# A change to a kernel

A Trainium2 kernel in raw Bass. Each change is traced through the code before it is run; then its result is given, and at the end why.

## The inputs

The reference program's inputs, by name, type and shape:

~~~text
x: float32 [2, 2048, 512]
ctx_2048: float32 [2, 154, 1024]
L0_attn_Wqkv: float32 [512, 1536]
L0_attn_bqkv: float32 [1536]
L0_attn_Wproj: float32 [512, 512]
L0_attn_bproj: float32 [512]
L0_attn_mapping: int32 [2048]
L0_xattn_Wq: float32 [512, 1024]
L0_xattn_Wkv: float32 [1024, 2048]
L0_xattn_null_kv: float32 [2, 64]
L0_xattn_Wout: float32 [1024, 512]
L0_xattn_ln_scale: float32 [512]
L0_xattn_ln_bias: float32 [512]
L0_ffn_Wr: float32 [512, 8]
L0_ffn_br: float32 [8]
L0_ffn_W1: float32 [8, 512, 512]
L0_ffn_b1: float32 [8, 512]
L0_ffn_W2: float32 [8, 512, 512]
L0_ffn_b2: float32 [8, 512]
~~~

## The kernel

This version passes the check below. Parts that the changes do not touch are left out, as marked.

~~~python
import concourse.bass as bass
from concourse import mybir
from concourse.alu_op_type import AluOpType as ALU
from contextlib import ExitStack
F32 = mybir.dt.float32
F32R = mybir.dt.float32r
I32 = mybir.dt.int32
ACT = mybir.ActivationFunctionType
AX = mybir.AxisListType
P = 128
B, M, D = 2, 2048, 512
T = B * M
NT = T // P
G = 4
NG = NT // G
KD = D // P
# ... lines 17 to 21 left out
EPS1 = 1e-5
# ... lines 23 to 33 left out
BURSTS = ((0, 3), (3, 6), (6, 8))
NS = len(BURSTS)
# ... lines 36 to 40 left out
def need(eng, sem, value):
    if not isinstance(value, int) or value > 0:
        eng.wait_ge(sem, value)
# ... lines 44 to 54 left out
def decoder_kernel(nc, x, ctx, wqkv, bqkv, wproj, bproj, mapping, wq2, wkv2, null_kv, wout, ln_scale, ln_bias,
                   wr, br, w1, b1, w2, b2, out):
# ... lines 57 to 64 left out
    with ExitStack() as keep:
# ... lines 66 to 114 left out
        with nc.Block() as block:
# ... lines 116 to 140 left out
            with ExitStack() as st:
                cross_attention(nc, block, sem, lambda *a: sb(*a, stack=st), tail, banks, x1_tiles, out_tiles, slots_dram, slot_tiles,
                                w1, w2, ident, upper, ones, minus_half, rev, token_int, token_f, lns_b, lnb_b,
                                br_b, wr_sb, k2, v2_main, v2_rest, early, big_h, big_l, tiles, turned_h, turned_l, wide, rows)
        release_sems()
        with ExitStack() as st:
            experts(nc, sem, lambda *a: sb(*a, stack=st), bank, slot_tiles, out_rows, w1, b1, w2, b2, ident,
                    big_h, big_l, tiles, turned_h, turned_l, wide, rows)
def setup(nc, block, sem, sb, bank, x_rows, ctx, wqkv, bqkv, wproj, bproj, mapping, wkv2, null_kv, ln_scale, ln_bias, wr, br,
# ... lines 150 to 220 left out
    def _(sp):
# ... lines 222 to 258 left out
        with nc.allow_non_contiguous_dma(reason="32 bytes of a row"):
# ... lines 260 to 316 left out
    def _(act):
# ... lines 318 to 343 left out
        for n in range(NC):
            split(n + 1)
            for c in range(HB if n < KB else 3):
                act.wait_ge(kv_done, m + 1)
                src = bank[2 + m % 3]
                if n < KB:
                    main, rest = (0, P) if c == 0 else (REM + 1, 0)
                    act.activation(k2[:, :, HB * n + c, main:main + P],
                                   src[:, 0:2 * P].rearrange("p (b k) -> p b k", b=B), ACT.Copy, scale=SCALE2)
                    act.activation(k2[:, :, HB * n + c, rest:rest + REM],
                                   src[:, 2 * P:2 * P + 64].rearrange("p (b k) -> p b k", b=B)[:, :, 0:REM],
                                   ACT.Copy, scale=SCALE2).then_inc(kv_evac, 1)
# ... lines 356 to 367 left out
        for c, place in ((0, LC), (1, REM)):
            act.activation(k2[:, :, c::2, place:place + 1],
                           null_k[:, 0:1].rearrange("p (a b c) -> p a b c", a=1, b=1)
                           .to_broadcast([P, B, KI // 2, 1]), ACT.Copy, scale=SCALE2)
# ... lines 372 to 389 left out
    def _(dve):
# ... lines 391 to 416 left out
        def norm(b):
# ... lines 418 to 426 left out
            dve.tensor_scalar(var_eps[:, :], mv[:, :, 1], EPS1, None, ALU.add).then_inc(xk_eps, 1)
# ... lines 428 to 590 left out
def self_attention(nc, block, sem, retire, sb, late, banks, x_rows, x_tiles, x1_tiles, ident, head_mask, minus_half, bproj_b, wq_h, wq_l,
# ... lines 592 to 606 left out
    top = sb("a_top", [P, 2, 2 * KD])
# ... lines 608 to 612 left out
    names = ("stats_done aggr_done eps_done rstd_done normed "
             "x_turned x_high x_low q_done q_evac k_ready v_ready s_done s_top s_shifted s_exp a_done sum_done "
# ... lines 615 to 626 left out
    def there(i):
        return 0 <= i < NG
    def tiled(n):
        return 0 <= n < NT
# ... lines 631 to 641 left out
    def _(sp):
# ... lines 643 to 674 left out
        for t in range(G):
            sp.wait_ge(x1_stored[t], 16 * NG)
    @block.gpsimd
    def _(pool):
        def segment(n, j):
            return pool.value_load(seg_tab[0:1, bass.ds(2 * n + j, 1)], min_val=0, max_val=B * NSEG - 1)
        def values(n):
            hold(pool, s["a_done"], n - 1)
            for j in range(2):
                g = segment(n, j)
                ins = pool.tensor_copy(v_seg[:, 2 * (n % 2) + j:2 * (n % 2) + j + 1, :], v1[:, bass.ds(g, 1), :])
            ins.then_inc(s["v_ready"], 1)
        def keys(n):
            hold(pool, s["s_done"], n - 1)
# ... lines 689 to 704 left out
        def step(i, t, n):
            if tiled(n + 1) and n >= 0:
                values(n + 1)
            if tiled(n + 2) and n >= 0:
                keys(n + 2)
            if t and i < NG:
# ... lines 711 to 735 left out
        values(0)
        pool.wait_ge(late["biases_loaded"], 16 * 6)
        for i in range(NG):
# ... lines 739 to 743 left out
    def _(act):
        def expo(n):
            act.wait_ge(s["s_shifted"], n + 1)
            act.activation(prob[:, n % 2, :], prob[:, n % 2, :], ACT.Exp, scale=SCALE1).then_inc(s["s_exp"], 1)
        def q_copy(i, c):
            act.wait_ge(s["q_done"], KD * i + c + 1)
            if i == NG:
# ... lines 751 to 782 left out
        def step(i, t, n):
            if t == 0:
                xt_copy(i + 1, 0)
                xt_copy(i + 1, 1)
                if tiled(n):
                    expo(n)
                xt_copy(i + 1, 2)
                xt_copy(i + 1, 3)
            elif i + 1 < NG:
# ... lines 792 to 795 left out
            if t == 3:
                q_copy(i + 1, 5 if i + 1 == NG else 3)
            if t in (1, 2) and tiled(n):
                expo(n + 1)
            if tiled(n):
                recip_copy(n)
            if t == 0 and tiled(n):
                expo(n + 1)
# ... lines 804 to 832 left out
        for i in range(NG):
# ... lines 834 to 837 left out
        q_copy(NG, 6)
        wo_split(1)
        first_expo(1)
        q_copy(NG, 7)
# ... lines 842 to 844 left out
    def _(dve):
        def row_stats(m):
# ... lines 847 to 855 left out
            dve.tensor_scalar(var_eps[:, k:k + 1], mv[:, k, 1:2], EPS1, None, ALU.add).then_inc(s["eps_done"], 1)
# ... lines 857 to 861 left out
        def shift(n):
            s3 = s_banks.rearrange("p h (j q) -> p h j q", q=BLK)
            dve.wait_ge(s["s_done"], n + 1)
            dve.tensor_reduce(top[:, n % 2, :].rearrange("p (h j) -> p h j", j=2), s3, AX.X, ALU.max)\
                .then_inc(s["s_top"], 1)
            dve.wait_ge(s["s_top"], n + 1)
            dve.tensor_tensor(prob[:, n % 2, :].rearrange("p (h j q) -> p h j q", j=2, q=BLK), s3,
                              top[:, n % 2, :].rearrange("p (h j q) -> p h j q", j=2, q=1)
# ... lines 870 to 1005 left out
        for i in range(NG):
# ... lines 1007 to 1010 left out
        dve.wait_ge(s["q_done"], KD * NG)
# ... lines 1012 to 1021 left out
    def _(pe):
# ... lines 1023 to 1029 left out
        def queries(i, c):
            pe.wait_ge(s["x_low"], G * (i + 1))
            need(pe, s["q_evac"], KD * i + c - 1)
            if i == NG:
                pe.wait_ge(s["w_low"], len(SPLIT_AT))
            for k in range(KD):
                last = product(pe, q_bank[c % 2][:, :],
                               [a[:, k, c * P:(c + 1) * P] for a in ((big_h, big_l) if i == NG else (wq_h, wq_l))],
                               [a[:, k, :] for a in (xt_h, xt_l)], k == 0, k == KD - 1)
            last.then_inc(s["q_done"], 1)
        def scores(n, mixed_before):
            i, t = n // G, n % G
            pe.wait_ge(s["q_evac"], KD * (i + 1))
            hold(pe, s["k_ready"], n + 1)
            hold(pe, s["s_shifted"], n)
            hold(pe, s["a_norm"], mixed_before)
            for j in range(2):
                for c in range(KD):
                    for h in range(4):
                        heads, keys = slice(32 * h, 32 * h + 32), slice(32 * c, 32 * c + 32)
                        last = pe.matmul(s_banks[keys, h, BLK * j:BLK * (j + 1)],
                                         k_seg[heads, 2 * (n % 2) + j, c, :],
                                         qt[heads, i % 2, c, t * P + BLK * j:t * P + BLK * (j + 1)],
                                         start=True, stop=True)
            last.then_inc(s["s_done"], 1)
# ... lines 1055 to 1067 left out
        def values(n, shifted_before):
            hold(pe, s["v_ready"], n + 1)
            hold(pe, s["s_exp"], n + 1)
            hold(pe, s["a_norm"], n)
            hold(pe, s["s_shifted"], shifted_before)
            for j in range(2):
                for h in range(4):
                    for c in range(KD):
                        heads, keys = slice(32 * h, 32 * h + 32), slice(32 * c, 32 * c + 32)
                        o = h * P + BLK * j
                        last = pe.matmul(a_banks[heads, c, BLK * j:BLK * (j + 1)],
                                         v_seg[keys, 2 * (n % 2) + j, heads], prob[keys, n % 2, o:o + BLK],
                                         start=True, stop=True)
            last.then_inc(s["a_done"], 1)
# ... lines 1082 to 1088 left out
        def first_scores(b):
# ... lines 1090 to 1094 left out
            pe.wait_ge(s["q_evac"], KD * NG + end)
# ... lines 1096 to 1101 left out
        def first(i, n):
# ... lines 1103 to 1109 left out
            if tiled(n):
                scores(n + 1, n)
            turn_x(i + 1, 3)
            if tiled(n):
                spread_recip(n)
                values(n, n + 2)
            queries(i + 1, 0)
        def middle(i, t, n):
            if tiled(n):
                sums(n)
                scores(n + 1, n)
                project(n - 1)
                spread_recip(n)
                values(n, n + 2)
            if i + 1 < NG:
# ... lines 1125 to 1128 left out
        def last(i, n):
            if tiled(n):
                sums(n)
            queries(i + 1, 5 if i + 1 == NG else 3)
            if tiled(n):
                spread_recip(n)
                values(n, n + 1)
                project(n - 1)
            if tiled(n + 1):
                scores(n + 1, n + 1)
# ... lines 1139 to 1168 left out
        scores(0, 0)
        for i in range(NG):
# ... lines 1171 to 1176 left out
        queries(NG, 6)
        first_scores(1)
        queries(NG, 7)
# ... lines 1180 to 1182 left out
def cross_attention(nc, block, sem, sb, late, banks, x1_tiles, out_tiles, slots_dram, slot_tiles, w1, w2, ident, upper,
# ... lines 1184 to 1202 left out
    before = sb("b_before", [P, G + 1, E])
# ... lines 1204 to 1206 left out
    names = ("padded wr_summed wr_negated x_loaded0 x_loaded1 x_loaded2 x_loaded3 x_normed x_turned "
             "x_high x_low q_done q_evac s_done s_max s_exp s_recip s_scaled pt_turned pt_evac pt_evac_act o_done "
             "ot_high ot_low w_done w_evac w_centred xr_biased x2_made y_turned y_evac l_done l_evac l_ready "
             "route_step route_exp counted counts_read routed scattered scatter_issued expert_high expert_low first_normed "
# ... lines 1211 to 1214 left out
    first_rows = [sem(f"b_first_rows{k}") for k in range(G)]
    expert_loaded = [sem("b_expert_loaded0"), sem("b_expert_loaded1")]
    ln = {k: {n: sem(f"b_{k}_{n}") for n in ("stats", "aggr", "eps", "rstd")} for k in kinds}
    s_banks, pt_bank, w_bank, q_bank, xy_bank = banks[:, 0:2, :], *(banks[:, k, :] for k in (2, 3, 4, 5))
    ot_bank = (banks[:, 6, :], banks[:, 7, :])
    NB = NG // B
    HERE = {0: 0, 1: 1, 2: 4, 3: 6}
    BATCHES = [(G * g, G) for g in range(NG - 1)] + [(NT - G, G - 1), (NT - 1, 1)]
    BASE = [sum(20 + c for _, c in BATCHES[:r]) for r in range(len(BATCHES))]
    TOPS, CHOSEN, READY = 2, 6, 13
    SENT = [16 * sum(c for _, c in BATCHES[:r]) for r in range(len(BATCHES) + 1)]
    LAST = len(BATCHES) - 1
    new_raw = qt[:, 0, :, :].rearrange("p c t -> p (c t)").rearrange("p (a n) -> p a n", a=2)
    new_h, new_l = (a[:, :, :].rearrange("p k n -> p (k n)").rearrange("p (m n) -> p m n", m=2) for a in (wq_h, wq_l))
    def run(step):
        for i in range(NG + 1):
            for t in range(G):
                step(i, t, G * i + t)
    def there(i):
        return 0 <= i < NG
    def tiled(n):
        return 0 <= n < NT
    def deferred(i, t):
        return t == 3 and there(i + 1)
    first_banks = [banks[:, k, :] for k in (0, 1, 3, 4)]
    def wo_part(a, u):
        return a[:, 2 * u:2 * u + 2, :]
    def row(n):
        return rows[:, n // G % 2, n % G, 0:D]
    @block.sync
    def _(sp):
        def load_rows(i):
            need(sp, s["scattered"], SENT[max(i - 1, 0)])
            for m in range(G * i, G * (i + 1)):
# ... lines 1249 to 1254 stand in the diff
            if t == 0 and there(i + 2):
# ... lines 1256 to 1266 stand in the diff
        run(step)
        for k in range(2 * G):
            sp.wait_ge(x2_stored[k], 16 * NT // (2 * G))
        sp.wait_ge(s["scattered"], SENT[LAST + 1])
        for k in range(G):
            sp.dma_start(rows[:, 0, k, :], slot_tiles[:, k, :]).then_inc(first_rows[k], 16)
    @block.gpsimd
    def _(pool):
        def power(kind, count):
            hold(pool, ln[kind]["eps"], count)
            k = (count - 1) % G if kind == "y" else 0
            pool.tensor_tensor(rstd[kind][:, k:k + 1], var_eps[kind][:, :], minus_half[:, 0:1], ALU.pow)\
                .then_inc(ln[kind]["rstd"], 1)
        def scatter(r):
            first, c = BATCHES[r]
            hold(pool, s["routed"], r + 1)
            for m in range(first, first + c):
                pool.indirect_dma_start(out=slots_dram, out_offset=bass.IndirectOffsetOnAxis(
                    ap=slot_idx[:, m % G:m % G + 1], axis=0), in_=rows[:, m // G % 2, m % G, :], in_offset=None)\
                    .then_inc(s["scattered"], 16)
        def step(i, t, n):
            if t == 3 and 0 < i < NG:
                scatter(i - 1)
            if t == 1 and there(i + 2):
                power("x", n)
            if n == NT - 1:
                power("y", n - 1)
                power("w", n)
            elif tiled(n - 2):
                power("y", n - 1)
            if n == NT + 1:
                scatter(LAST - 1)
                scatter(LAST)
                pool.sem_inc(s["scatter_issued"], 1)
            if tiled(n):
                hold(pool, xr_loaded[n % (2 * G)], 16 * (n // (2 * G) + 1))
                pool.tensor_tensor(row(n), row(n), lnb_b[:, :], ALU.add).then_inc(s["xr_biased"], 1)
# ... lines 1304 to 1311 left out
    def _(act):
        def expo(n, b):
            need(act, s["s_max"], NS * (n - 1) + b + 1)
            for j in range(*BURSTS[b]):
                for h in range(2):
                    o = (j - BURSTS[b][0]) * L2
                    last = act.activation(prob[:, n % 2, j, h:h + 2 * L2 - 1:2], s_banks[:, h, o:o + L2], ACT.Exp,
                                          bias=neg_top[:, n % 2, h, j:j + 1],
                                          accum_out=total[:, n % 2, h, j:j + 1])
            last.then_inc(s["s_exp"], 1)
# ... lines 1322 to 1324 left out
        def pt_copy(n, u):
            if u == 0:
                need(act, s["o_done"], n)
            need(act, s["pt_turned"], 5 * n + u + 1)
            act.activation(pt[:, 4 * u:4 * u + 4, :], pt_bank.rearrange("p (c t) -> p c t", c=4), ACT.Copy)\
                .then_inc(s["pt_evac_act"], 1)
# ... lines 1331 to 1335 left out
        def ot_copy(n, u):
            need(act, s["o_done"], n + 1)
            if u == 1:
                need(act, s["w_done"], n)
            act.activation(ot_h[:, 4 * u:4 * u + 4, :], ot_bank[u].rearrange("p (c t) -> p c t", c=4),
                           ACT.Copy).then_inc(s["ot_high"], 1)
        def w_copy(n):
            need(act, s["w_done"], n + 1)
            need(act, s["x2_made"], n)
            act.activation(ws[:, :], w_bank, ACT.Copy).then_inc(s["w_evac"], 1)
        def route_exp(r):
            need(act, s["route_step"], BASE[r] + TOPS)
            k = slice(BATCHES[r][0] % G, BATCHES[r][0] % G + BATCHES[r][1])
            act.activation(p_e[:, k, :], q_e[:, k, :], ACT.Exp).then_inc(s["route_exp"], 1)
        def turned_y(n):
            need(act, s["y_turned"], n + 1)
            act.activation(yt[:, :, :], xy_bank.rearrange("p (c t) -> p c t", c=KD), ACT.Copy)\
                .then_inc(s["y_evac"], 1)
        def wo_split(u):
            act.wait_ge(late["wo_loaded"][u], 16)
            act.activation(wo_part(wo_h, u), wo_part(late["wo_raw"], u), ACT.Copy).then_inc(late["wo_high"], 1)
        def opening():
            xt_copy(1, 0)
            xt_copy(1, 1)
            pt_copy(0, 0)
            xt_copy(1, 2)
            xt_copy(1, 3)
            act.wait_ge(s["padded"], 1)
            expo(1, 0)
            pt_copy(0, 2)
            wo_split(3)
            q_copy(1, 0)
            pt_copy(0, 3)
            expo(1, 1)
            q_copy(1, 1)
            expo(1, 2)
            ot_copy(0, 0)
            ot_copy(0, 1)
            q_copy(1, 2)
        def expert_split(k):
            m, cols = k // 4, slice(k % 4 * 512, k % 4 * 512 + 512)
# ... lines 1377 to 1386 stand in the diff
                route_exp(LAST - 1)
                w_copy(n - 1)
                turned_y(n - 1)
                route_exp(LAST)
                for k in range(G):
                    need(act, s["first_turned"], k + 1)
                    act.activation(xt_h[:, :, k * P:(k + 1) * P],
                                   first_banks[k].rearrange("p (k t) -> p k t", k=KD), ACT.Copy)\
                        .then_inc(s["first_high"], 1)
            if n >= NT:
                return
            if tiled(n):
                pt_copy(n, 0)
            if n == NT - 1:
                expert_split(6)
            if t == 2 and there(i - 1):
                route_exp(i - 1)
            if turning:
                xt_copy(i + 1, 0)
                xt_copy(i + 1, 1)
            if tiled(n + 1):
                expo(n + 1, 0)
            if tiled(n):
                pt_copy(n, 2)
            if turning:
                xt_copy(i + 1, 2)
            if tiled(n):
                pt_copy(n, 3)
            if turning:
# ... lines 1416 to 1423 stand in the diff
                q_copy(i + 1, 1)
            if not deferred(i, t) and tiled(n - 1):
                w_copy(n - 1)
            if t == 3 and querying:
                q_copy(i + 1, 7)
            if tiled(n - 2):
                turned_y(n - 2)
            if n == NT - 1:
# ... lines 1432 to 1439 stand in the diff
                ot_copy(n, 0)
            if deferred(i, t) and tiled(n - 1):
                w_copy(n - 1)
            if tiled(n):
                ot_copy(n, 1)
            if t in (1, 2) and querying:
                q_copy(i + 1, 2 * t + 1)
        run(step)
    @block.vector
    def _(dve):
        dve.memset(before[:, :, :], 0.0)
        def norm_stats(kind, count, src, eps):
            dve.bn_stats(stats[kind][:, :], src).then_inc(ln[kind]["stats"], 1)
            hold(dve, ln[kind]["stats"], count)
            both = mean_var(count - 1) if kind == "y" else mv[kind][:, :]
            dve.bn_aggr(both, stats[kind][:, :]).then_inc(ln[kind]["aggr"], 1)
            need(dve, ln[kind]["aggr"], count)
            dve.tensor_scalar(var_eps[kind][:, :], both[:, 1:2], eps, None, ALU.add)\
                .then_inc(ln[kind]["eps"], 1)
        def mean_var(n):
            return rows[:, n // G % 2, n % G, D + 2:D + 4]
        def top(n, b):
            first, end = BURSTS[b]
            need(dve, s["s_done"], NS * (n - 1) + b + 1)
            dve.tensor_reduce(neg_top[:, n % 2, :, first:end],
                              s_banks[:, :, 0:(end - first) * L2].rearrange("p h (j k) -> p h j k", k=L2), AX.X,
                              ALU.max, negate=True).then_inc(s["s_max"], 1)
        def scale(n, b):
            first, end = BURSTS[b]
            need(dve, s["s_exp"], NS * (n - 1) + b + 1)
            heads = recip[:, n % 2, :, first:end]
            dve.reciprocal(heads, total[:, n % 2, :, first:end]).then_inc(s["s_recip"], 1)
            need(dve, s["s_recip"], NS * (n - 1) + b + 1)
            p = prob[:, n % 2, first:end, 0:2 * L2].rearrange("p j (k h) -> p j k h", h=2)
            dve.tensor_tensor(p, p, heads.rearrange("p h (j k) -> p j k h", k=1)
                              .to_broadcast([P, end - first, L2, 2]), ALU.mult).then_inc(s["s_scaled"], 1)
        def pt_copy(n, u):
            need(dve, s["pt_turned"], 5 * n + u + 1)
            dve.tensor_copy(pt[:, 4 * u:4 * u + 4, :], pt_bank.rearrange("p (c t) -> p c t", c=4))\
                .then_inc(s["pt_evac"], 1)
# ... lines 1480 to 1485 left out
        def ot_copy(n, u):
            need(dve, s["ot_high"], 2 * n + u + 1)
            dve.tensor_tensor(ot_l[:, 4 * u:4 * u + 4, :], ot_bank[u].rearrange("p (c t) -> p c t", c=4),
                              ot_h[:, 4 * u:4 * u + 4, :].bitcast(F32), ALU.subtract).then_inc(s["ot_low"], 1)
        def w_stats(n):
            need(dve, s["w_evac"], n + 1)
            norm_stats("w", n + 1, ws[:, :], EPS2)
            dve.scalar_tensor_tensor(ws[:, :], ws[:, :], mv["w"][:, 0:1], lns_b[:, :], ALU.subtract, ALU.mult)\
                .then_inc(s["w_centred"], 1)
        def x_stats(i, k):
            need(dve, s[f"x_loaded{k}"], 16 * (i + 1))
            norm_stats("x", G * i + k + 1, xn[:, k, :], EPS1)
# ... lines 1498 to 1501 left out
        def add_residual(n):
            need(dve, s["w_centred"], n + 1)
            need(dve, ln["w"]["rstd"], n + 1)
            need(dve, s["xr_biased"], n + 1)
            dve.scalar_tensor_tensor(row(n), ws[:, :], rstd["w"][:, :], row(n), ALU.mult, ALU.add)\
                .then_inc(s["x2_made"], 1)
        def logits(n):
            need(dve, s["l_done"], n + 1)
            dve.scalar_tensor_tensor(logit[:, n % G, :], neg_wr[:, :], mean_var(n)[:, 0:1], xy_bank[:, 0:E],
                                     ALU.mult, ALU.add).then_inc(s["l_evac"], 1)
            need(dve, s["l_evac"], n + 1)
            need(dve, ln["y"]["rstd"], n + 1)
            dve.scalar_tensor_tensor(logit[:, n % G, :], logit[:, n % G, :], rstd["y"][:, n % G:n % G + 1],
                                     br_b[:, :], ALU.mult, ALU.add).then_inc(s["l_ready"], 1)
        def router(first, steps):
            for k, op in enumerate(steps):
# ... lines 1518 to 1526 left out
        def route_tops(r):
            c, k, _, _ = places(r)
            lg, top4, rank4 = logit[:, k, :], c4["top4"][:, k], c4["rank4"][:, k]
            need(dve, s["l_ready"], BATCHES[r][0] + c)
            router(BASE[r], [
                lambda: dve.tensor_reduce(top4, lg, AX.X, ALU.max),
                lambda: dve.tensor_tensor(q_e[:, k, :], lg, by8(top4, c), ALU.subtract),
                lambda: dve.tensor_tensor(r_e[:, k, :], lg, by8(top4, c), ALU.is_ge),
                lambda: dve.tensor_tensor(r_e[:, k, :], r_e[:, k, :], rev_by(c), ALU.mult),
                lambda: dve.tensor_reduce(rank4, r_e[:, k, :], AX.X, ALU.max),
                lambda: dve.tensor_tensor(onehot[:, k, :], rev_by(c), by8(rank4, c), ALU.is_equal),
            ])
        def route_gates(r):
            c, k, m, here = places(r)
            gate, slot, spare = c4["gate4"][:, k], c4["slot4"][:, k], token_f[:, m]
            def put(col):
                return here[:, k, col:col + 1].rearrange("p t a -> p (t a)")
            need(dve, s["route_exp"], r + 1)
            need(dve, ln["y"]["rstd"], BATCHES[r][0] + c)
            router(BASE[r] + CHOSEN, [
                lambda: dve.tensor_reduce(c4["sum4"][:, k], p_e[:, k, :], AX.X, ALU.add),
                lambda: dve.reciprocal(gate, c4["sum4"][:, k]),
                lambda: dve.tensor_tensor(put(D + 3), rstd["y"][:, k], gate, ALU.mult),
                lambda: dve.tensor_copy(put(D), gate),
                lambda: dve.tensor_scalar(put(D + 1).bitcast(I32), token_int[:, m], 0, None, ALU.add),
                lambda: dve.tensor_scalar(slot, c4["rank4"][:, k], -float(CAP), float(CAP * E - T), ALU.mult,
                                          ALU.add),
                lambda: dve.tensor_tensor(slot, slot, spare, ALU.subtract),
            ])
        def read_counts(r):
            need(dve, s["counted"], r + 1)
            need(dve, s["l_done"], BATCHES[r][0] + G + 1)
            dve.tensor_copy(counts[:, :, :, :].rearrange("p a t e -> p (a t e)"),
                            xy_bank[:, 64:64 + 2 * G * E]).then_inc(s["counts_read"], 1)
# ... lines 1561 to 1583 left out
        def first_scale():
            first, end = BURSTS[NS - 1]
            dve.wait_ge(late["e_exp"], NS)
            heads = recip[:, 0, :, first:end]
            dve.reciprocal(heads, total[:, 0, :, first:end]).then_inc(late["e_recip"], 1)
            dve.wait_ge(late["e_recip"], NS)
            p = prob[:, 0, first:end, 0:2 * L2].rearrange("p j (k h) -> p j k h", h=2)
            dve.tensor_tensor(p, p, heads.rearrange("p h (j k) -> p j k h", k=1)
                              .to_broadcast([P, end - first, L2, 2]), ALU.mult).then_inc(late["e_scaled"], 1)
        def wo_split(u):
            dve.wait_ge(late["wo_high"], u + 1)
            dve.tensor_tensor(wo_part(wo_l, u), wo_part(late["wo_raw"], u), wo_part(wo_h, u).bitcast(F32),
                              ALU.subtract).then_inc(late["wo_low"], 1)
        def opening():
            dve.memset(prob[:, 1, :, 2 * L2:PAIR], 0.0).then_inc(s["padded"], 1)
            xt_copy(1, 0)
            xt_copy(1, 1)
            first_scale()
            top(1, 0)
            xt_copy(1, 2)
            pt_copy(0, 1)
            xt_copy(1, 3)
            wo_split(2)
            scale(1, 0)
            wo_split(3)
            top(1, 1)
            pt_copy(0, 4)
            scale(1, 1)
            top(1, 2)
            scale(1, 2)
            ot_copy(0, 0)
            ot_copy(0, 1)
            dve.wait_ge(s["wr_summed"], 1)
            dve.tensor_scalar(neg_wr[:, :], w_bank[:, 0:E], -1.0, None, ALU.mult).then_inc(s["wr_negated"], 1)
        def expert_split(k):
            m, cols = k // 4, slice(k % 4 * 512, k % 4 * 512 + 512)
# ... lines 1620 to 1629 stand in the diff
                norm_stats("y", n - 1, row(n - 2), EPS1)
                logits(n - 2)
                route_tops(LAST - 1)
                route_gates(LAST - 1)
                w_stats(n - 1)
                add_residual(n - 1)
                need(dve, s["x2_made"], n)
                norm_stats("y", n, row(n - 1), EPS1)
                route_slots(LAST - 1)
                logits(n - 1)
                route_tops(LAST)
                route_gates(LAST)
                route_slots(LAST)
                need(dve, s["scatter_issued"], 1)
                for k in range(4, 8):
                    expert_split(k)
                for k in range(G):
                    dve.wait_ge(first_rows[k], 16)
                    dve.tensor_scalar(xn[:, k, :], rows[:, 0, k, 0:D], rows[:, 0, k, D + 2:D + 3],
                                      rows[:, 0, k, D + 3:D + 4], ALU.subtract, ALU.mult)\
                        .then_inc(s["first_normed"], 1)
                for k in range(G):
                    need(dve, s["first_high"], k + 1)
                    dve.tensor_tensor(xt_l[:, :, k * P:(k + 1) * P],
                                      first_banks[k].rearrange("p (k t) -> p k t", k=KD),
                                      xt_h[:, :, k * P:(k + 1) * P].bitcast(F32), ALU.subtract)\
                        .then_inc(s["first_low"], 1)
                need(dve, s["first_low"], G)
            if n >= NT:
                return
            if turning:
# ... lines 1661 to 1668 stand in the diff
                pt_copy(n, 1)
            if t == 1 and there(i + 2):
                x_stats(i, 0)
            if t == 2 and there(i - 1):
                route_gates(i - 1)
            if t == 3 and there(i - 1):
                route_slots(i - 1)
            if tiled(n + 1):
# ... lines 1677 to 1683 stand in the diff
                norm_stats("y", n - 1, row(n - 2), EPS1)
            if t == 1 and there(i + 2):
                x_norm(i, 0)
            if turning:
# ... lines 1688 to 1695 stand in the diff
                w_stats(n - 1)
            if t and there(i + 2):
                x_stats(i, t)
            if tiled(n + 1):
                if t == 0:
                    top(n + 1, 2)
                    scale(n + 1, 1)
                else:
                    scale(n + 1, 1)
                    top(n + 1, 2)
            if not deferred(i, t) and n != NT - 1 and tiled(n - 1):
                add_residual(n - 1)
            if t and there(i + 2):
                x_norm(i, t)
            if tiled(n + 1):
                scale(n + 1, 2)
            if tiled(n):
                ot_copy(n, 0)
            if n == NT - 1:
                add_residual(n - 1)
            if not deferred(i, t) and tiled(n):
                ot_copy(n, 1)
            if t == 2 and there(i - 1):
                read_counts(i - 1)
            if tiled(n - 2):
                logits(n - 2)
            if deferred(i, t) and tiled(n - 1):
                w_stats(n - 1)
            if deferred(i, t) and tiled(n):
                ot_copy(n, 1)
            if t == 1 and there(i - 1):
                route_tops(i - 1)
        run(step)
    @block.tensor
    def _(pe):
        def turn_p(n, u):
            if u == 0:
                need(pe, s["s_scaled"], NS * n)
            evac, value = ((s["pt_evac"], 2 * n), (s["pt_evac_act"], 3 * n + 1), (s["pt_evac"], 2 * n + 1),
                           (s["pt_evac_act"], 3 * n + 2), (s["pt_evac_act"], 3 * n + 3))[u]
            need(pe, evac, value)
            for k in range(4):
                if u == 0:
                    o = 2 * PAIR * k + 2 * P
                    src = flat[:, n % 2, o:o + P]
                else:
                    o = 2 * PAIR * (u - 1) + (k if k < 2 else PAIR + 2 * (REM + 1) + k - 2)
                    src = flat[:, n % 2, o:o + 2 * P - 1:2]
                last = pe.transpose(pt_bank[:, k * P:(k + 1) * P], src, ident[:, :])
            last.then_inc(s["pt_turned"], 1)
        def scores(n, b):
            first, end = BURSTS[b]
            need(pe, s["s_exp"], NS * (n - 1) + b)
            if n % G == 0:
                need(pe, s["q_evac"], KI * (n // G - 1) + end)
            for j in range(first, end):
                for h in range(2):
                    rows_h, o = slice(D2 * h, D2 * h + D2), (j - first) * L2
                    last = pe.matmul(s_banks[:, h, o:o + L2],
                                     qt[rows_h, n // G % 2, j, n % G * P:(n % G + 1) * P],
                                     k2[rows_h, n // (G * NB), j, :], start=True, stop=True)
            last.then_inc(s["s_done"], 1)
        def values(n):
# ... lines 1759 to 1785 left out
        def output(n, first, end):
            need(pe, s["ot_low"], 2 * n + first // 4 + 1)
            if first == 0:
                need(pe, s["w_evac"], n)
                if n == 0:
                    pe.wait_ge(s["wr_negated"], 1)
                    pe.wait_ge(late["wo_low"], 4)
            for c in range(first, end):
                w = 2 * (c % 4) + c // 4
                last = product(pe, w_bank, [a[:, c, :] for a in (ot_h, ot_l)],
                               [a[:, w, :] for a in (wo_h, wo_l)], c == 0, c == KI - 1)
            if end == KI:
                last.then_inc(s["w_done"], 1)
# ... lines 1799 to 1809 left out
        def turn_y(n):
            need(pe, s["x2_made"], n + 1)
            need(pe, s["l_evac"], n)
            need(pe, s["counts_read"], min((n - 1) // G, LAST - 1))
            need(pe, s["x_low"], min(G * ((n + 2) // G + 1), NT - G))
            for k in range(KD):
                last = pe.transpose(xy_bank[:, k * P:(k + 1) * P], row(n)[:, k * P:(k + 1) * P], ident[:, :])
            last.then_inc(s["y_turned"], 1)
        def count(r):
            first, c = BATCHES[r]
            if r < LAST - 1:
                bank = xy_bank
                need(pe, s["y_evac"], first + G + 1)
            else:
                bank = pt_bank
                need(pe, s["pt_evac"], 2 * NT)
                need(pe, s["route_step"], BASE[r - 1] + READY + BATCHES[r - 1][1] + 1)
            need(pe, s["route_step"], BASE[r] + CHOSEN)
            oh = onehot[:, first % G:first % G + c, :].rearrange("p t e -> p (t e)")
            pe.matmul(bank[:, 64:64 + c * E], upper[:, :], oh, start=True, stop=True)
            pe.matmul(bank[:, 64 + c * E:64 + 2 * c * E], ones[:, :], oh, start=True, stop=True)\
                .then_inc(s["counted"], 1)
        def logits(n):
            need(pe, s["y_evac"], n + 1)
            for k in range(KD):
                last = pe.matmul(xy_bank[:, 0:E], yt[:, k, :], wr_sb[:, k, :], start=k == 0, stop=k == KD - 1)
            last.then_inc(s["l_done"], 1)
        def step(i, t, n):
            if n == NT:
                output(n - 1, 0, 3)
                turn_y(n - 2)
                output(n - 1, 3, 4)
                output(n - 1, 4, 6)
                logits(n - 2)
                output(n - 1, 6, 8)
                count(LAST - 1)
                turn_y(n - 1)
                logits(n - 1)
                count(LAST)
                need(pe, s["s_exp"], NS * (NT - 1))
                need(pe, s["w_evac"], NT)
                need(pe, s["q_evac"], KI * (NG - 1))
                for k in range(G):
                    need(pe, s["first_normed"], k + 1)
                    for c in range(KD):
                        last = pe.transpose(first_banks[k][:, c * P:(c + 1) * P], xn[:, k, c * P:(c + 1) * P],
                                            ident[:, :])
                    last.then_inc(s["first_turned"], 1)
            if n >= NT:
                return
# ... lines 1860 to 1865 stand in the diff
                scores(n + 1, 0)
            if now:
                turn_p(n, 0)
            if turning:
                turn_x(i + 1, 0)
            if past:
                output(n - 1, 0, 2)
            if now:
                turn_p(n, 1)
            if turning:
                turn_x(i + 1, 1)
            if past:
                output(n - 1, 2, 4)
            if now:
                turn_p(n, 2)
            if turning:
                turn_x(i + 1, 2)
            if asked and t == 3:
                queries(i + 1, 6, 0, 2)
            elif past:
                output(n - 1, 4, 6)
            if now:
                turn_p(n, 3)
            if turning:
                turn_x(i + 1, 3)
            if asked and t == 3:
                queries(i + 1, 6, 2, 4)
            if ahead:
                scores(n + 1, 1)
            if past:
                if asked and t == 3:
                    output(n - 1, 4, 6)
                else:
                    output(n - 1, 6, 8)
            if asked and t == 1 and i:
                queries(i + 1, 1)
            if now:
                turn_p(n, 4)
            if asked and t == 3:
                queries(i + 1, 7)
            if shown:
                turn_y(n - 2)
            if asked and t < 3 and (i or t > 1):
                queries(i + 1, (0, 2, 4)[t])
            if past and asked and t == 3:
                output(n - 1, 6, 7)
            if ahead:
                scores(n + 1, 2)
            if now:
                values(n)
            if t == 2 and there(i - 1):
                count(i - 1)
            if shown:
                logits(n - 2)
            if past and asked and t == 3:
# ... lines 1921 to 1926 stand in the diff
            turn_x(1, 0)
            turn_x(1, 1)
            pe.wait_ge(late["e_exp"], NS)
            scores(1, 0)
            pe.wait_ge(late["e_scaled"], NS)
            turn_p(0, 0)
            turn_x(1, 2)
            turn_p(0, 1)
            turn_x(1, 3)
            turn_p(0, 2)
            queries(1, 0)
            turn_p(0, 3)
            scores(1, 1)
            queries(1, 1)
            turn_p(0, 4)
            scores(1, 2)
            values(0)
            for k in range(KD):
                last = pe.matmul(w_bank[:, 0:E], ones[:, :], wr_sb[:, k, :], start=k == 0, stop=k == KD - 1)
            last.then_inc(s["wr_summed"], 1)
            queries(1, 2)
        run(step)
def experts(nc, sem, sb, bank, slot_tiles, out_rows, w1, b1, w2, b2, ident, big_h, big_l, y, xt_h,
            xt_l, wide, rows):
    raw = wide[:, 0, :, :].rearrange("p c t -> p (c t)").rearrange("p (a n) -> p a n", a=2)
    w_h, w_l = ([a[:, :, :].rearrange("p k n -> p (k n)").rearrange("p (m k n) -> p m k n", m=2, k=KD),
                 sb(f"c_w_{k}", [P, 2, KD, D], F32R)] for k, a in (("h", big_h), ("l", big_l)))
    b1_col = sb("c_b1", [P, 2, KD])
    b2_b = sb("c_b2", [P, 2, D])
    gate, token = sb("c_gate", [P, 2, G]), sb("c_token", [P, 2, G], I32)
    base = sb("c_base", [P, 2, G, D])
    h = wide[:, 1, G:G + 2, :]
    ht_h, ht_l = sb("c_ht_h", [P, KD, G * P], F32R), sb("c_ht_l", [P, KD, G * P], F32R)
    res = wide[:, 1, 0:G, :]
# ... lines 1961 to 1979 left out
    with block as block:
        @block.sync
        def _(sp):
            def load(e, par):
                if not (isinstance(e, int) and e == 0):
# ... lines 1985 to 1989 left out
                    for m, w in enumerate((w1, w2)):
# ... lines 1991 to 2025 left out
        def _(act):
# ... lines 2027 to 2030 left out
            def scale_bias(e, par):
# ... lines 2032 to 2034 left out
                for k in range(G):
                    act.activation(base[:, par, k, :], b2_b[:, par, :], ACT.Copy, scale=rows[:, par, k, D:D + 1])\
# ... lines 2037 to 2168 left out
~~~

## The check

Each version is built for the chip and then run in the instruction-level simulator with its race detector on. The run must end, and the outputs must be finite and agree with the reference within bounds. A version can fail by a data race, a semaphore race, a deadlock, NaN or inf, wrong values, a read of memory that it has not written, or a refusal by the build. The simulator fills memory that was never written with NaN and refuses most reads of bytes that still belong to an earlier tile.

## Change 1, to the kernel above

~~~diff
--- before.py
+++ after.py
@@ -1249,6 +1249,11 @@
                 need(sp, x2_stored[m % (2 * G)], 16 * (m // (2 * G)))
                 sp.dma_start(row(m), x1_tiles[:, m, :]).then_inc(xr_loaded[m % (2 * G)], 16)
         def step(i, t, n):
+            if n == NT - G - 1:
+                need(sp, s["s_done"], NS * n)
+                for m, w in enumerate((w1, w2)):
+                    sp.dma_start(new_raw[:, m, :].rearrange("p (k n) -> p k n", k=KD),
+                                 w[0, :, :].rearrange("(k p) n -> p k n", p=P)).then_inc(expert_loaded[m], 16)
             if tiled(n - 2):
                 need(sp, s["x2_made"], n - 1)
                 sp.dma_start(out_tiles[:, n - 2, :], row(n - 2)).then_inc(x2_stored[(n - 2) % (2 * G)], 16)
@@ -1256,11 +1261,6 @@
                 for k in range(G):
                     need(sp, s["x_turned"], G * i + k + 1)
                     sp.dma_start(xn[:, k, :], x1_tiles[:, G * (i + 2) + k, :]).then_inc(s[f"x_loaded{k}"], 16)
-            if n == NT - G:
-                need(sp, s["s_done"], NS * (n - 1))
-                for m, w in enumerate((w1, w2)):
-                    sp.dma_start(new_raw[:, m, :].rearrange("p (k n) -> p k n", k=KD),
-                                 w[0, :, :].rearrange("(k p) n -> p k n", p=P)).then_inc(expert_loaded[m], 16)
             if t == 3 and there(i + 1):
                 load_rows(i + 1)
         load_rows(0)
@@ -1377,10 +1377,28 @@
             if k % 4 == 0:
                 act.wait_ge(expert_loaded[m], 16)
             act.activation(new_h[:, m, cols], new_raw[:, m, cols], ACT.Copy).then_inc(s["expert_high"], 1)
+        def closing(t, n):
+            pt_copy(n, 0)
+            if t == 2:
+                route_exp(NG - 2)
+            expo(n + 1, 0)
+            expert_split(2 * t)
+            pt_copy(n, 2)
+            pt_copy(n, 3)
+            expo(n + 1, 1)
+            w_copy(n - 1)
+            turned_y(n - 2)
+            expert_split(2 * t + 1)
+            expo(n + 1, 2)
+            ot_copy(n, 0)
+            ot_copy(n, 1)
         def step(i, t, n):
             turning, querying = t == 0 and there(i + 1), there(i + 1)
             if n == 0:
                 opening()
+                return
+            if i == NG - 1 and t < 3:
+                closing(t, n)
                 return
             if n == NT:
                 turned_y(n - 2)
@@ -1416,8 +1434,6 @@
                 xt_copy(i + 1, 3)
             if t == 3 and querying:
                 q_copy(i + 1, 6)
-            if i == NG - 1 and t < 3:
-                expert_split(2 * t)
             if tiled(n + 1):
                 expo(n + 1, 1)
             if t == 1 and i and querying:
@@ -1432,8 +1448,6 @@
                 expert_split(7)
             if t < 3 and querying and (i or t > 1):
                 q_copy(i + 1, (0, 2, 4)[t])
-            if i == NG - 1 and t < 3:
-                expert_split(2 * t + 1)
             if tiled(n + 1):
                 expo(n + 1, 2)
             if tiled(n):
@@ -1620,10 +1634,39 @@
             need(dve, s["expert_high"], k + 1)
             dve.tensor_tensor(new_l[:, m, cols], new_raw[:, m, cols], new_h[:, m, cols].bitcast(F32),
                               ALU.subtract).then_inc(s["expert_low"], 1)
+        def closing(t, n):
+            top(n + 1, 0)
+            pt_copy(n, 1)
+            add_residual(n - 2)
+            need(dve, s["x2_made"], n - 1)
+            norm_stats("y", n - 1, row(n - 2), EPS1)
+            scale(n + 1, 0)
+            top(n + 1, 1)
+            if t:
+                expert_split(2 * t - 2)
+            pt_copy(n, 4)
+            if t == 2:
+                route_gates(NG - 2)
+            scale(n + 1, 1)
+            top(n + 1, 2)
+            w_stats(n - 1)
+            scale(n + 1, 2)
+            ot_copy(n, 0)
+            ot_copy(n, 1)
+            if t == 2:
+                read_counts(NG - 2)
+            logits(n - 2)
+            if t == 1:
+                route_tops(NG - 2)
+            if t:
+                expert_split(2 * t - 1)
         def step(i, t, n):
             turning = t == 0 and there(i + 1)
             if n == 0:
                 opening()
+                return
+            if i == NG - 1 and t < 3:
+                closing(t, n)
                 return
             if n == NT:
                 need(dve, s["x2_made"], n - 1)
@@ -1661,8 +1704,6 @@
                 xt_copy(i + 1, 0)
             if tiled(n + 1):
                 top(n + 1, 0)
-            if i == NG - 1 and 0 < t < 3:
-                expert_split(2 * t - 2)
             if turning:
                 xt_copy(i + 1, 1)
             if tiled(n):
@@ -1677,7 +1718,7 @@
                 scale(n + 1, 0)
             if turning:
                 xt_copy(i + 1, 2)
-            if t == 0 and tiled(n - 2):
+            if (t == 0 or n == NT - 1) and tiled(n - 2):
                 add_residual(n - 2)
             if tiled(n - 2):
                 need(dve, s["x2_made"], n - 1)
@@ -1688,8 +1729,6 @@
                 xt_copy(i + 1, 3)
             if tiled(n + 1):
                 top(n + 1, 1)
-            if i == NG - 1 and 0 < t < 3:
-                expert_split(2 * t - 1)
             if tiled(n):
                 pt_copy(n, 4)
             if not deferred(i, t) and tiled(n - 1):
@@ -1860,6 +1899,9 @@
             if n == 0:
                 opening()
                 return
+            if i == NG - 1 and t < 3:
+                closing(t, n)
+                return
             past, now, ahead, asked = tiled(n - 1), tiled(n), tiled(n + 1), there(i + 1)
             turning, shown = asked and t == 0, tiled(n - 2)
             if ahead:
@@ -1921,6 +1963,24 @@
                 output(n - 1, 7, 8)
             if asked and t in (1, 2):
                 queries(i + 1, 2 * t + 1)
+        def closing(t, n):
+            scores(n + 1, 0)
+            turn_p(n, 0)
+            output(n - 1, 0, 2)
+            turn_p(n, 1)
+            output(n - 1, 2, 4)
+            turn_p(n, 2)
+            scores(n + 1, 1)
+            turn_p(n, 3)
+            output(n - 1, 4, 6)
+            turn_p(n, 4)
+            output(n - 1, 6, 8)
+            turn_y(n - 2)
+            scores(n + 1, 2)
+            values(n)
+            if t == 2:
+                count(NG - 2)
+            logits(n - 2)
         def opening():
             pe.wait_ge(late["normed"], NT + 2 * G)
             pe.wait_ge(late["x1_made"], NT)
~~~

### Trace

1. The diff, hunk by hunk.
 - SP: the load of w1/w2 into `new_raw` (`qt[:, 0]`) moves from n = 28 to the start of n = 27, on `s_done` and `expert_loaded`.
 - ACT: `closing(t, n)` replaces the general step for n = 28..30. `expert_split(2 * t)` moves ahead of `pt_copy(n, 2)`. It writes `new_h`, `pt`, `prob`, `total`, `ws`, `yt`, `ot_h` and, at t = 2, `p_e`.
 - ACT: the old split calls are removed.
 - DVE: `closing` for n = 28..30 changes when `add_residual`, `norm_stats`, `expert_split`, `route_gates`, `w_stats`, and at t = 0 `scale(n + 1, 1)` and `top(n + 1, 2)`, are issued.
 - DVE general step: the old splits are removed and `add_residual(n - 2)` is added at n = 31.
 - PE: `closing` for n = 28..30 puts `scores(n + 1, 1)` before `turn_p(n, 3)` and `output(n - 1, 4, 6)` after it.

2. SP load. With NT = 32 and G = 4 the step is n = 27. The wait is `NS * n` = 81, and the old one was 3 * (28 - 1) = 81. `scores(27, 2)` brings `s_done` to 3 * 26 + 3 = 81. Tiles 24..27 read `qt[..., n // G % 2]` = slot 0, and tiles 28..31 read slot 1. Could the earlier wait starve its own producer? `load_rows(7)` follows it on SP, but `scores(27, 2)` runs in PE step 26 and needs only rows loaded at n = 23 or earlier. The same threshold protects the same bytes, so this closes.

3. ACT `expert_split(0)` at n = 28 writes `wq_h`, which `queries(7, 7)` reads. That product stands in PE step 27 before `values(27)`. ACT `pt_copy(28, 0)` needs `o_done` 28, which follows `values(27)`. The Trainium skill (TensorE page) says that matmuls complete in program order. The write is therefore after the last read. For k = 4 (n = 30) ACT waits for `expert_loaded[1]`. DVE splits 0,1 run at n = 29, 2,3 at n = 30, and each waits for `expert_high` k + 1. Splits 4..7 remain at n = 32. Nothing is lost.

4. PE order at n = 28, against its partners.
 - `scores(29, 1)` needs `s_exp` 85, from `expo(29, 0)`, which ACT issues before the split and before `pt_copy(28, 2)`.
 - `turn_p(28, 3)` needs `pt_evac_act` 86, `pt_copy(28, 2)`; `turn_p(28, 4)` needs 87, `pt_copy(28, 3)`, which needs turn 3 only.
 - `output(27, 4, 6)` needs `ot_low` 56, from `ot_copy(27, 1)` at the end of DVE step 27.
 - `scores(29, 2)` needs `s_exp` 86, from `expo(29, 1)`, which needs `top(29, 1)`, and that needs `scores(29, 1)`.
 The chain has no cycle. `scale(29, 1)` before `top(29, 2)` is also satisfied, since the scale needs `s_exp` 86 only.

5. Residuals. Old: n = 28 made tiles 26 and 27, n = 29 made 28, n = 30 made 29. New: n = 28 makes 26, n = 29 makes 27, n = 30 makes 28, n = 31 makes 29 early and 30 after `ot_copy(n, 0)`; n = 32 makes 31. Each tile is made once. Is `ws` overwritten too soon? `w_copy(n - 1)` needs `x2_made` n - 1, which is `add_residual(n - 2)`, issued earlier in the same DVE step. Each `add_residual(n - 2)` waits for `ln["w"]["rstd"]` n - 1 before `w_stats(n - 1)` rewrites `var_eps["w"]`. PE `turn_y(n - 2)` needs `x2_made` n - 1, now produced early in DVE step n. The Pool lines 1304 to 1311 are left out; the printed counts at n = 31 fit one `power("w", n)` per step. No fault shows here.

6. Routing of batch 6, tiles 24..27. `route_tops(6)` at n = 29 follows `logits(27)`, giving `l_ready` 28. `route_exp(6)` at n = 30 needs its second route step. `count(6)` needs `y_evac` 29, from ACT `turned_y(28)` in the same step, and `read_counts(6)` needs `l_done` 29 and runs before DVE `logits(28)`. These are in order.

7. `route_gates(6)` has moved relative to a neighbour. In the old step n = 30 it came after `pt_copy(n, 1)` and before `norm_stats("y", n - 1, ...)`. In `closing(2, 30)` the order is `add_residual(28)`, `norm_stats("y", 29, row(28), EPS1)`, `scale`, `top`, `expert_split(2)`, `pt_copy(30, 4)`, then `route_gates(NG - 2)`. Is anything read by the gates rewritten as a consequence of `norm_stats("y", 29)`?

8. The gates contain `tensor_tensor(put(D + 3), rstd["y"][:, k], gate, ALU.mult)`. Batch 6 is (24, 4), so k covers tile columns 0..3. Tile 24's value was written by `power("y", 25)` at column (25 - 1) % 4 = 0. Pool step 30 takes `elif tiled(n - 2)` and issues `power("y", 29)`, whose column is (29 - 1) % 4 = 0. It writes `rstd[kind][:, k:k + 1]`, the same bytes.

9. What orders that Pool write after the DVE read? `power` holds only for `ln["y"]["eps"]` 29. That increment is made by the third instruction of `norm_stats("y", 29)`, now ahead of the gates on DVE. In the old order the gates were issued earlier on DVE, with routing-step waits, before eps 29 could arrive. Now eps 29 fires while DVE still has scale, top, split and `pt_copy(30, 4)` to do. No printed Pool wait names `route_step`.

10. Does the reverse order hold instead? `route_gates(6)` waits for `ln["y"]["rstd"]` at `BATCHES[6][0] + c` = 28, met by `power("y", 28)`. The first wait for 29 is in `logits(28)`, after the gates. So the Pool write and DVE read of `rstd["y"][:, 0:1]` have no order either way. The Trainium skill's architecture page states that engines run in parallel and meet only through semaphores. The omitted Pool lines stand after this `power` call in the step and cannot hold it back. At n = 6, 10, .. 26 the general step keeps gates before the norm; only n = 30 breaks it.

11. The practical result would often be tile 28's rstd in tile 24's column D + 3 for this batch, a wrong value downstream. The race detector meets the unordered pair at n = 30, ahead of the final comparison.

12. Forecast: no deadlock, stale weight buffer or missed residual is found. The `expert_split`, `scores` and `add_residual` moves are covered by waits. The fault is the Pool write of `rstd["y"]` column 0 by `power("y", 29)` against the DVE read in `route_gates(6)`, present on every schedule. A data race is expected first, with wrong values as its consequence.

Verdict before the run: it fails with a data race (chance of passing: 4 in 100).

### Result

The version failed with a data race.

~~~text
RaceCondition: Single-core race (core 0)
READ(b_y_rstd) without proper synchronization with prior op WRITE(b_y_rstd) which is Pool instruction #395, but this READ is only synchronized with Pool instructions through #394.
Prior Instruction I-10254 :  PL TensorTensor out=[dt.float32@b_y_rstd_set:[[4, 128], [1, 1]]] in=[dt.float32@b_y_var_set:[[1, 128], [1, 1]], dt.float32@minus_half_set:[[4, 128], [1, 1]]] op=AluOpType.pow  update:S[b_y_rstd]++1
Current Instruction I-13790 : DVE TensorTensor wait:S[b_route_step]>=152 out=[dt.float32@rows_set+515:[[4128, 128], [516, 4]]] in=[dt.float32@b_y_rstd_set:[[4, 128], [1, 4]], dt.float32@b_gate4_set:[[4, 128], [1, 4]]] op=AluOpType.mult  update:S[b_route_step]++1
~~~

## Trying a fix

Steps 8 to 10 found it: Pool #395 is `power("y", 29)` on `b_y_rstd` column 0; the DVE read at `b_route_step` 152 = 144 + 6 + 2 is the `put(D + 3)` product of `route_gates(6)`. The gates must precede `norm_stats("y", 29)`, whose eps increment releases Pool.

~~~diff
--- before.py
+++ after.py
@@ -1638,4 +1638,6 @@
             top(n + 1, 0)
             pt_copy(n, 1)
+            if t == 2:
+                route_gates(NG - 2)
             add_residual(n - 2)
             need(dve, s["x2_made"], n - 1)
@@ -1646,6 +1648,4 @@
                 expert_split(2 * t - 2)
             pt_copy(n, 4)
-            if t == 2:
-                route_gates(NG - 2)
             scale(n + 1, 1)
             top(n + 1, 2)
~~~

`power("y", 29)` waits for eps 29, which DVE now raises only after the gates, as before the change. The gates need `route_exp` 7, which ACT issues right after `pt_copy(30, 0)`, and rstd 28 from Pool step 29, so no cycle appears. No count or space changes. The remaining risk is a second fault in the reordered residuals or splits, hidden so far or resting on left-out Pool lines. Chance of passing: 90 in 100.

The patched version passed the check.

The run confirms that the moved call ends the race with no deadlock and no second fault in the simulator; the patched version was not run on a chip. The patch cures the fault: the gates read before DVE raises the eps count that Pool waits for. It gives up the later place of the gates, so `norm_stats("y", 29)` and what follows it in DVE's step again stand behind `route_exp(6)`. `add_residual(28)` stood in step 29 before the change and ahead of the gates in change 1; the patch puts it behind `route_exp(6)` too, which the cure does not need. The gates could also stand after `add_residual(28)`, directly before `norm_stats("y", 29)`. Nor must they precede that norm, as the try says: a Pool wait for `route_step` 153, the count that the `put(D + 3)` product raises, before `power("y", 29)` would order the write after the read as well. Neither of these was run.

## Why change 1 failed

The rule that decides the case comes from the code's waits: a write that reuses a column must be ordered after the last read of its old value. A wait for the old value's count gives the read its data, but does not hold the next writer back.

Before the change, `route_gates(i - 1)` preceded the `norm_stats` whose eps increment releases that writer. DVE's own order protected the column.

The trace in hindsight. The verdict and its cause were right. Steps 7 to 10 decided it. The message settles the doubt over Pool: step 9 spoke only of printed waits, and step 10's remark about the omitted Pool lines covers those later in the same step, not those of earlier ones; the detector found no ordering through them. Step 5's account of `power("w", n)` rested on left-out lines, and the patched version, which has the same residual order, raised nothing there. That version also supports the closures in steps 2 to 6 within the simulator. The wrong values that step 12 expects as a consequence were not observed: the failing run reported the race.

To carry over. When a consumer of a small rotating buffer is moved within its engine's order, find the instruction whose semaphore releases the next write of the same column, and check that the read still comes before it, or that the writer itself waits for a count that is raised only once the read is done.
